# A change to a kernel

A Trainium2 kernel in raw Bass. Each change is traced through the code before it is run; then its result is given, and at the end why.

## The inputs

From the reference program:

~~~python
kernel_name = 'mk_macaron_d1_jaxref_r4_947a31'
_drawn_inputs = setup_inputs
def setup_inputs(seed: int=0):
    np.random.seed(seed)
    _w = jnp.asarray
    def _L0_attn_setup():
        import jax, jax.numpy as jnp
        import numpy as np
        H = 32
        HKV = 8
        D = 1024
        HD = D // H
        S = 256
        MASK_OUT = 0.9
        MIN_REMAIN = 128
        THETA = 10000.0
        def rope_tables(seq_len, hd):
            inv_freq = 1.0 / THETA ** (jnp.arange(0, hd, 2, dtype=jnp.float32) / hd)
            t = jnp.arange(seq_len, dtype=jnp.float32)
            freqs = jnp.outer(t, inv_freq)
            emb = jnp.concatenate([freqs, freqs], axis=-1)
            return (jnp.cos(emb), jnp.sin(emb))
        def rotate_half(x):
            x1, x2 = jnp.split(x, 2, axis=-1)
            return jnp.concatenate([-x2, x1], axis=-1)
        def apply_rope(x, cos, sin):
            return x * cos + rotate_half(x) * sin
        key = jax.random.key(seed)
        k0, k1, k2, k3, k4 = jax.random.split(key, 5)
        hidden_states = jax.random.normal(k0, (1, S, D), jnp.float32)
        Wq = jax.random.normal(k1, (D, D), jnp.float32) * 0.02
        Wk = jax.random.normal(k2, (HKV * HD, D), jnp.float32) * 0.02
        Wv = jax.random.normal(k3, (HKV * HD, D), jnp.float32) * 0.02
        Wo = jax.random.normal(k4, (D, D), jnp.float32) * 0.02
        return {'hidden_states': hidden_states, 'Wq': Wq, 'Wk': Wk, 'Wv': Wv, 'Wo': Wo}
    _L0_attn_in = _L0_attn_setup()
    def _L0_ffn_setup():
        import jax, jax.numpy as jnp
        import numpy as np
        K_TOP = 8
        key = jax.random.key(seed)
        k1, k2, k3 = jax.random.split(key, 3)
        B, S, H, E = (4, 1024, 1024, 64)
        hidden_states = jax.random.normal(k1, (B, S, H), dtype=jnp.float32)
        router_weight = jax.random.normal(k2, (E, H), dtype=jnp.float32)
        router_bias = jnp.zeros((E,), dtype=jnp.float32)
        expert_bias = jax.random.normal(k3, (E, H), dtype=jnp.float32) * 0.1
        return {'hidden_states': hidden_states, 'router_weight': router_weight, 'router_bias': router_bias, 'expert_bias': expert_bias}
    _L0_ffn_in = _L0_ffn_setup()
    _d = {'L0_attn_hidden_states': _L0_attn_in['hidden_states'], 'L0_attn_Wq': _L0_attn_in['Wq'], 'L0_attn_Wk': _L0_attn_in['Wk'], 'L0_attn_Wv': _L0_attn_in['Wv'], 'L0_attn_Wo': _L0_attn_in['Wo'], 'L0_ffn_router_weight': _L0_ffn_in['router_weight'], 'L0_ffn_router_bias': _L0_ffn_in['router_bias'], 'L0_ffn_expert_bias': _L0_ffn_in['expert_bias']}
    _x0 = _d['L0_attn_hidden_states']
    _d['L0_attn_hidden_states'] = jax.random.normal(jax.random.fold_in(jax.random.key(seed), 1), (1, 2048, 1024), dtype=_x0.dtype)
    del _x0
    return _d
def setup_inputs(seed=0):
    import zlib
    import numpy as np
    out = dict(_drawn_inputs(seed))
    spreads = {'L0_ffn_router_bias': (0.0, 0.8)}
    factors = {'L0_attn_Wq': 2.863, 'L0_attn_Wk': 2.668}
    for name, (base, spread) in spreads.items():
        noise = np.random.default_rng([zlib.crc32(name.encode()), seed]).standard_normal(out[name].shape)
        drawn = base * np.exp(spread * noise) if base else spread * noise
        out[name] = jnp.asarray(drawn.astype(out[name].dtype))
    for name, factor in factors.items():
        out[name] = (out[name] * factor).astype(out[name].dtype)
    return out
~~~

## The kernel

This version passes the check below. Parts that the changes do not touch are left out, as marked.

~~~python
from contextlib import ExitStack
import math
import numpy as np
import concourse.bass as bass
from concourse import mybir
ALU = mybir.AluOpType
ACT = mybir.ActivationFunctionType
AX = mybir.AxisListType
F32 = mybir.dt.float32
BF16 = mybir.dt.bfloat16
I32 = mybir.dt.int32
P = 128
S, D = 2048, 1024
H, HKV, HD = 32, 8, 32
REP = H // HKV
E, TOP = 64, 8
KEEP = max(min(S, 128), S - int(S * 0.9))
THETA = 10000.0
EPS = 1e-5
SCALE = float(np.float32(1.0) / np.sqrt(np.float32(HD)))
TILES = S // P
DC = D // P
QK = (H + HKV) * HD
QKC = QK // P
QKV = QK + HKV * HD
PARTS = 3
VW = HD + 1
BANK = 512
MASKED = -2.0 ** 124
OPEN = -2.0 ** 123
WINDOW = 7
(TAB_Z, TAB_SLOPE, TAB_K, TAB_COUNT, TAB_OPEN, TAB_INVN, TABS) = range(7)
ORDER = list(range(1, TILES, 2)) + list(range(TILES - 2, -1, -2))
U = 2
def normal_point(p):
    lo, hi = -8.0, 8.0
    for _ in range(60):
        z = (lo + hi) / 2
        lo, hi = (z, hi) if 0.5 * (1 + math.erf(z / math.sqrt(2))) < p else (lo, z)
    return z
def shape_constants():
    inv = (np.float32(1.0) / np.float32(THETA) ** (np.arange(0, HD, 2, dtype=np.float32) / np.float32(HD)))
# ... lines 43 to 62 left out
    steps = np.tile(np.concatenate([np.tile(np.arange(8), REP), np.tile(np.arange(1, 9), REP)]), (P, 1)).astype(np.float32)
    return {"rope": rope, "tab": tab, "eye": eye, "future": future, "steps": steps}
def ffn_vector(nc, dve, link, t, sm, b):
    for j in range(2):
# ... lines 67 to 93 left out
def bank2(psum, first, width=2 * BANK):
    return psum[:, first:first + 4, :].rearrange("p b n -> p (b n)")[:, 0:width]
def ffn_tensor(nc, pe, t, sm, b):
    transpose8(nc, pe, t, sm["xn"], t + 1, b, 4 * t, sm["xT"])
# ... lines 98 to 112 left out
    yield
def transpose8(nc, pe, t, ready, count, b, bank, done):
    pe.wait_ge(ready, count)
    for c in range(DC):
        last = nc.tensor.transpose(b.psum[:, bank + c // 4, (c % 4) * P:(c % 4 + 1) * P],
                                   b.xn[:, t, c * P:(c + 1) * P], b.eye[:, :])
    last.then_inc(done, 1)
def ffn_scalar(nc, act, t, sm, b):
    act.wait_ge(sm["xT"], t + 1)
    copy_xT(nc, t, b, 4 * t, sm["xTcopy"])
    yield
    act.wait_ge(sm["negmax"], t + 1)
    nc.scalar.activation(b.e64[:, t, :], b.psum[:, 4 * t + 2, 0:E], ACT.Exp, bias=b.small[:, t, 0:1],
                         accum_out=b.small[:, t, 1:2]).then_inc(sm["expd"], 1)
    yield
    act.wait_ge(sm["mixT"], t + 1)
    nc.scalar.activation(b.mixT[:, t, :], b.psum[0:E, 4 * t + 3, 0:P], ACT.Copy).then_inc(sm["mixTcopy"], 1)
    yield
def copy_xT(nc, t, b, bank, done):
    for j in range(2):
        nc.scalar.activation(b.xT[:, t, 4 * j:4 * j + 4, :].rearrange("p c n -> p (c n)"),
                             b.psum[:, bank + j, :], ACT.Copy).then_inc(done, 1)
def rstd_pool(nc, pool, t, var, count, done, b):
    plink = b.plink
    pool.wait_ge(var, count)
    v, r, a = b.pw[:, t, 0:1], b.pw[:, t, 1:2], b.pw[:, t, 2:3]
    plink(nc.gpsimd.tensor_scalar(v, b.mv[:, t, 1:2], EPS, None, ALU.add))
    plink(nc.gpsimd.tensor_tensor(r, v, b.mhalf[:, 0:1], ALU.pow))
    plink(nc.gpsimd.tensor_tensor(a, r, r, ALU.mult))
    plink(nc.gpsimd.tensor_tensor(a, a, v, ALU.mult))
    plink(nc.gpsimd.tensor_scalar(a, a, -0.5, 1.5, ALU.mult, ALU.add))
    nc.gpsimd.tensor_tensor(b.rstd[:, t, 0:1], r, a, ALU.mult).then_inc(done, 1)
def interleave(parts):
    parts = list(parts)
    while parts:
        parts = [p for p in parts if next(p, "end") != "end"]
def flat(x):
    return x.rearrange("p c n -> p (c n)")
class Names:
    pass
def semaphores(nc, ctx, names, prefix):
    return {n: ctx.enter_context(nc.semaphore(f"{prefix}_{n}")) for n in names.split()}
def clear(nc, sems):
    nc.all_engine_barrier()
    for s in sems:
        nc.gpsimd.sem_clear(s)
    nc.all_engine_barrier()
def linker(engine, sem):
    count = [0]
    def link(ins):
        count[0] += 1
        ins.then_inc(sem, 1)
        engine.wait_ge(sem, count[0])
    return link
def ffn_buffers(nc, ctx, b, phase):
    sb = lambda n, s, d=F32: ctx.enter_context(nc.sbuf_tensor(f"{phase}_{n}", s, d))
# ... lines 169 to 181 left out
FFN_SEMS = "x bn var rstd xn xT xTcopy logits negmax expd mix mixT mixTcopy mixed x1 vchain pchain out "
def phase_a(nc, b, x_dram, dram):
    with ExitStack() as ctx:
        sb = lambda n, s, d=F32: ctx.enter_context(nc.sbuf_tensor(n, s, d))
# ... lines 186 to 203 left out
            def _(sp):
                sp.dma_start(wqkv[:, :, :], dram["wqkv"].rearrange("(c p) n -> p c n", p=P)).then_inc(su["w"], 16)
                sp.dma_start(b.router[:, :, :], dram["router"].rearrange("(c p) e -> p c e", p=P)).then_inc(su["w"], 16)
                sp.dma_start(b.ebias[:, :], dram["ebias"]).then_inc(su["w"], 16)
                sp.dma_start(b.rbias[:, :], dram["rbias"]).then_inc(su["w"], 16)
                sp.dma_start(b.eye[:, :], dram["eye"]).then_inc(su["w"], 16)
                sp.dma_start(b.future[:, :], dram["future"]).then_inc(su["w"], 16)
                sp.dma_start(b.steps[:, :], dram["steps"]).then_inc(su["w"], 16)
                sp.dma_start(b.tab[:, :, :], dram["tab"].rearrange("(t p) c -> p t c", p=P)).then_inc(su["w"], 16)
                sp.wait_ge(su["w"], 8 * 16)
            @block.vector
            def _(dve):
                nc.vector.memset(b.ones[:, :], 1.0)
                nc.vector.memset(b.mhalf[:, :], -0.5)
                nc.vector.memset(b.minus[:, :], -1.0)
                nc.vector.memset(moments[:, :, :, :], 0.0)
                nc.vector.memset(b.v_all[:, :, :, :], 1.0)
                nc.vector.memset(k1[:, :, :, :], 1.0).then_inc(su["fill"], 1)
                dve.wait_ge(su["w"], 8 * 16)
                nc.vector.tensor_copy(b.eye16[:, :], b.eye[:, :])
                nc.vector.tensor_copy(b.future16[:, :], b.future[:, :])
        with nc.Fori(0, TILES // U) as it, ExitStack() as ctx2:
            sm = semaphores(nc, ctx2, FFN_SEMS + "tabs x1out var2 rstd2 h hT hTcopy qkv cosd sind vcopy rot qkT "
                            "qkTcopy kk mom momsum y prod sums guess high left middle low deviation", "a")
            loaded = [ctx2.enter_context(nc.semaphore(f"a_load{t}")) for t in range(U)]
            with nc.Block() as block:
                @block.sync
                def _(sp):
                    for t in range(U):
                        rows = bass.ds((it * U + t) * P, P)
                        sp.dma_start(b.x[:, t, :], x_dram[rows, :]).then_inc(loaded[t], 16)
                        sp.dma_start(rope[:, t, :], dram["rope"][rows, :]).then_inc(loaded[t], 16)
                        sp.dma_start(tab[:, t, :], dram["tab"][rows, :]).then_inc(loaded[t], 16)
                    for t in range(U):
                        rows = bass.ds((it * U + t) * P, P)
                        sp.wait_ge(sm["x1"], t + 1)
                        sp.dma_start(dram["x1"][rows, :], b.x[:, t, :]).then_inc(sm["x1out"], 16)
                    for t in range(U):
                        for part, done in enumerate(("high", "middle", "low")):
                            sp.wait_ge(sm[done], (3 * t + 3) if part == 0 else t + 1)
                            for r in range(REP):
                                sp.dma_start(dram["qk_parts"][part, it * U + t, :, r::REP, :],
                                             parts[r * HD:(r + 1) * HD, t, part, :, :]).then_inc(sm["out"], 16)
                    sp.wait_ge(sm["x1out"], 16 * U)
                    sp.wait_ge(sm["out"], 16 * U * PARTS * REP)
                @block.tensor
                def _(pe):
                    def tile(t):
                        yield from ffn_tensor(nc, pe, t, sm, b)
                        transpose8(nc, pe, t, sm["h"], t + 1, b, 4 * t + 2, sm["hT"])
                        yield
                        pe.wait_ge(sm["hTcopy"], 2 * t + 2)
                        pe.wait_ge(sm["x1"], t + 1)
                        for c in range(DC):
                            for j in range(QKV // BANK):
                                last = nc.tensor.matmul(b.psum[:, 4 * t + j, :], b.xT[:, t, c, :],
                                                        wqkv[:, c, j * BANK:(j + 1) * BANK],
                                                        start=(c == 0), stop=(c == DC - 1))
                        last.then_inc(sm["qkv"], 1)
                        yield
                        pe.wait_ge(sm["rot"], t + 1)
                        pe.wait_ge(sm["vcopy"], t + 1)
                        for c in range(QKC):
                            last = nc.tensor.transpose(
                                b.psum[:, 4 * t + c // 4, (c % 4) * P:(c % 4 + 1) * P],
                                qk[:, t, 4 * c:4 * c + 4, :].rearrange("p h d -> p (h d)"), b.eye[:, :])
                        last.then_inc(sm["qkT"], 1)
                        yield
                        pe.wait_ge(sm["kk"], t + 1)
                        for g in range(HKV):
                            last = nc.tensor.matmul(b.psum[:, 4 * t + 3, g * VW:(g + 1) * VW],
                                                    krep[:, t, g, :, :].rearrange("p r d -> p (r d)"),
                                                    k1[:, t, g, :], start=True, stop=True)
                        last.then_inc(sm["mom"], 1)
                        yield
                        pe.wait_ge(sm["momsum"], t + 1)
                        pe.wait_ge(sm["qkTcopy"], 3 * t + 3)
                        for g in range(HKV):
                            for r in range(REP):
                                q = slice(r * HD, (r + 1) * HD)
                                last = nc.tensor.matmul(b.psum[:, 4 * t + r, g * VW:(g + 1) * VW], qkT[q, t, g, :],
                                                        moments[q, t, g, :], start=True, stop=True)
                        last.then_inc(sm["y"], 1)
                        yield
                    interleave(tile(t) for t in range(U))
                @block.scalar
                def _(act):
                    def tile(t):
                        yield from ffn_scalar(nc, act, t, sm, b)
                        act.wait_ge(sm["hT"], t + 1)
                        act.wait_ge(sm["logits"], t + 1)
                        copy_xT(nc, t, b, 4 * t + 2, sm["hTcopy"])
                        yield
                        act.wait_ge(sm["qkv"], t + 1)
                        act.wait_ge(sm["sind"], 3 * t + 3)
                        nc.scalar.activation(b.v_all[:, it * U + t, :, 0:HD],
                                             b.psum[:, 4 * t + 2, 256:512].rearrange("p (g d) -> p g d", g=HKV),
                                             ACT.Copy).then_inc(sm["vcopy"], 1)
                        yield
                        act.wait_ge(sm["qkT"], t + 1)
                        for j, c in enumerate((0, 4, 8)):
                            w = min(4, QKC - c)
                            nc.scalar.activation(qkT[:, t, c:c + w, :].rearrange("p c n -> p (c n)"),
                                                 b.psum[:, 4 * t + j, 0:w * P], ACT.Copy).then_inc(sm["qkTcopy"], 1)
                            nc.scalar.activation(parts[:, t, 0, c:c + w, :].rearrange("p c n -> p (c n)"),
                                                 b.psum[:, 4 * t + j, 0:w * P], ACT.Copy).then_inc(sm["high"], 1)
                        yield
                        act.wait_ge(sm["left"], t + 1)
                        nc.scalar.activation(flat(parts[:, t, 1, :, :]), flat(left[:, t, :, :]), ACT.Copy)\
                            .then_inc(sm["middle"], 1)
                        yield
                    interleave(tile(t) for t in range(U))
                @block.gpsimd
                def _(pool):
                    b.plink = plink = linker(pool, sm["pchain"])
                    def tile(t):
                        rstd_pool(nc, pool, t, sm["var"], t + 1, sm["rstd"], b)
                        yield
                        pool.wait_ge(sm["xn"], t + 1)
                        rstd_pool(nc, pool, t, sm["var2"], t + 1, sm["rstd2"], b)
                        yield
                        pool.wait_ge(sm["rot"], t + 1)
                        for r in range(REP):
                            nc.gpsimd.tensor_copy(krep[:, t, :, r, :], qk[:, t, H:, :])
                        nc.gpsimd.tensor_copy(k1[:, t, :, 0:HD], qk[:, t, H:, :]).then_inc(sm["kk"], 1)
                        yield
                        pool.wait_ge(sm["deviation"], t + 1)
                        mean, sq, t0, sl = (gs[:, t, j, :] for j in range(4))
                        col = lambda c: tab[:, t, c:c + 1]
                        plink(nc.gpsimd.tensor_scalar(t0, sq, col(TAB_Z), None, ALU.mult))
                        plink(nc.gpsimd.tensor_tensor(t0, t0, mean, ALU.add))
                        plink(nc.gpsimd.tensor_scalar(t0, t0, col(TAB_OPEN), None, ALU.add))
                        plink(nc.gpsimd.tensor_scalar(sl, sq, col(TAB_SLOPE), None, ALU.mult))
                        nc.gpsimd.tensor_copy(b.t_all[:, it * U + t, :], t0)
                        nc.gpsimd.tensor_copy(b.slope_all[:, it * U + t, :], sl).then_inc(sm["guess"], 1)
                        yield
                    interleave(tile(t) for t in range(U))
                @block.vector
                def _(dve):
                    link = linker(dve, sm["vchain"])
                    def tile(t):
# ... lines 345 to 374 left out
                        yield
                        dve.wait_ge(sm["high"], 3 * t + 3)
                        nc.vector.tensor_tensor(flat(left[:, t, :, :]), flat(qkT[:, t, :, :]),
                                                flat(parts[:, t, 0, :, :]), ALU.subtract).then_inc(sm["left"], 1)
                        yield
                        dve.wait_ge(sm["middle"], t + 1)
                        nc.vector.tensor_tensor(flat(parts[:, t, 2, :, :]), flat(left[:, t, :, :]),
                                                flat(parts[:, t, 1, :, :]), ALU.subtract).then_inc(sm["low"], 1)
                        dve.wait_ge(sm["mom"], t + 1)
                        if t:
# ... lines 385 to 418 left out
                    interleave(tile(t) for t in range(U))
            clear(nc, [*sm.values(), *loaded])
def phase_c(nc, b, dram, out):
    with ExitStack() as ctx:
        sb = lambda n, s, d=F32: ctx.enter_context(nc.sbuf_tensor(n, s, d))
# ... lines 424 to 428 left out
            def _(sp):
                sp.dma_start(wo[:, :, :], dram["wo"].rearrange("(c p) n -> p c n", p=P)).then_inc(su["w"], 16)
                sp.wait_ge(su["w"], 16)
        with nc.Fori(0, TILES // U) as it, ExitStack() as ctx2:
            sm = semaphores(nc, ctx2, FFN_SEMS + "aT aTcopy proj xsum", "c")
            loaded = [ctx2.enter_context(nc.semaphore(f"c_load{t}")) for t in range(U)]
            with nc.Block() as block:
                @block.sync
                def _(sp):
                    for t in range(U):
                        rows = bass.ds((it * U + t) * P, P)
                        sp.dma_start(b.xn[:, t, :], dram["attn"][rows, :]).then_inc(loaded[t], 16)
                        sp.dma_start(b.x[:, t, :], dram["x1"][rows, :]).then_inc(loaded[t], 16)
                    for t in range(U):
                        rows = bass.ds((it * U + t) * P, P)
                        sp.wait_ge(sm["x1"], t + 1)
                        sp.dma_start(out[rows, :], b.x[:, t, :]).then_inc(sm["out"], 16)
                    sp.wait_ge(sm["out"], 16 * U)
                @block.tensor
                def _(pe):
                    def tile(t):
                        transpose8(nc, pe, t, loaded[t], 32, b, 4 * t + 2, sm["aT"])
                        yield
                        pe.wait_ge(sm["aTcopy"], 2 * t + 2)
                        for c in range(DC):
                            for j in range(2):
                                last = nc.tensor.matmul(b.psum[:, 4 * t + j, :], b.xT[:, t, c, :],
                                                        wo[:, c, j * BANK:(j + 1) * BANK],
                                                        start=(c == 0), stop=(c == DC - 1))
                        last.then_inc(sm["proj"], 1)
                        yield
                        yield from ffn_tensor(nc, pe, t, sm, b)
                    interleave(tile(t) for t in range(U))
                @block.scalar
                def _(act):
                    def tile(t):
                        act.wait_ge(sm["aT"], t + 1)
                        copy_xT(nc, t, b, 4 * t + 2, sm["aTcopy"])
                        yield
                        act.wait_ge(sm["proj"], t + 1)
                        yield from ffn_scalar(nc, act, t, sm, b)
                    interleave(tile(t) for t in range(U))
                @block.gpsimd
                def _(pool):
                    b.plink = linker(pool, sm["pchain"])
                    def tile(t):
                        rstd_pool(nc, pool, t, sm["var"], t + 1, sm["rstd"], b)
                        yield
                    interleave(tile(t) for t in range(U))
                @block.vector
                def _(dve):
                    link = linker(dve, sm["vchain"])
                    def tile(t):
                        dve.wait_ge(loaded[t], 32)
                        dve.wait_ge(sm["proj"], t + 1)
                        link(nc.vector.tensor_tensor(b.x[:, t, :], b.x[:, t, :], bank2(b.psum, 4 * t), ALU.add))
                        yield
                        yield from ffn_vector(nc, dve, link, t, sm, b)
                    interleave(tile(t) for t in range(U))
            clear(nc, [*sm.values(), *loaded])
def uses_of_slots():
    return [(p, h, c, min(2 * BANK, P * (i + 1) - 2 * BANK * c))
            for p, i in enumerate(ORDER) for h in range(REP) for c in range(-(-P * (i + 1) // (2 * BANK)))]
Q_ROWS = ((0, 0, 1, 1), (0, 2, 1, 2))
K_ROWS = ((0, 1, 0, 1), (2, 0, 2, 1))
def phase_b(nc, b, dram):
    uses = uses_of_slots()
    evacuated = {}
    for n, (p, h, c, w) in enumerate(uses):
        evacuated[p, h] = n + 1
    chunks = [-(-P * (i + 1) // (2 * BANK)) for i in ORDER]
    blocks_before = [sum(ORDER[q] + 1 for q in range(p)) for p in range(TILES + 1)]
    full = P * TILES
    with ExitStack() as ctx:
        sb = lambda n, s, d=F32: ctx.enter_context(nc.sbuf_tensor(n, s, d))
        q_sb = sb("q_sb", [P, 2, 2, REP, P], BF16)
        k_sb = sb("k_sb", [P, 2, TILES, P], BF16)
        v_sb = sb("v_sb", [P, TILES, VW])
        tg = sb("tg", [P, TILES, REP])
        slg = sb("slg", [P, TILES, REP])
        sc = sb("sc", [P, 3, REP, S])
        ex = sb("ex", [P, REP, S])
        keys = sb("keys", [P, S])
        junk = sb("junk", [P, 2, S], BF16)
        passed = sb("passed", [P, S], BF16)
        pT = sb("pT", [P, 3, REP * P])
        mx = sb("mx", [P, 3, 2, REP])
        nmx = sb("nmx", [P, 2, REP])
        sgn = sb("sgn", [P, 2, 3, REP])
        tt = sb("tt", [P, 2, 4, REP])
        dd = sb("dd", [P, 2, 3, REP])
        pw = sb("pw_b", [P, 8, REP])
        cnt = sb("cnt", [P, 2, REP])
        d = sb("d", [P, REP])
        js = sb("js", [P, 6, REP])
        sel = sb("sel", [P, 2, REP, 8])
        dirn = sb("dirn", [P, REP], I32)
        flip = sb("flip", [P, REP], I32)
        near = sb("near", [P, REP, 8])
        pick = sb("pick", [P, 2, REP, 8])
        dk = sb("dk", [P, 2, REP])
        gap = sb("gap", [P, 4, REP])
        bad = sb("bad", [P, REP])
        badh = sb("badh", [1, REP], I32)
        rec = sb("rec", [P, 2, REP])
        o_sb = sb("o_sb", [P, 2, REP, HD])
        fb = sb("fb", [P, 8])
        fbi = sb("fbi", [P, 8], I32)
        psum = b.psum
        def slot(n):
            return bank2(psum, 2 * (n % 2))
        def width(p):
            return P * (ORDER[p] + 1)
        def wide(x):
            return x.rearrange("p (h o) -> p h o", o=1).broadcast_to([P, REP, 8])
        def mine(p, h):
            nb = ORDER[p] + 1
            return range(nb * h // REP, nb * (h + 1) // REP)
        with nc.Fori(0, HKV) as g, ExitStack() as ctx2:
            sm = semaphores(nc, ctx2, "k vt s evac nmx t1 t2 t3 expd vchain pchain dist thr sel prob pT "
                            "pTcopy pv bad badsum norm junk", "b")
            loaded = [ctx2.enter_context(nc.semaphore(f"b_q{n}")) for n in range(2)]
            written = [ctx2.enter_context(nc.semaphore(f"b_written{n}")) for n in range(2)]
            with nc.Block() as block:
                def store(sp, p):
                    sp.wait_ge(sm["norm"], p + 1)
                    sp.dma_start(dram["attn"][ORDER[p] * P:(ORDER[p] + 1) * P, bass.ds(g * P, P)],
                                 o_sb[:, p % 2, :, :].rearrange("p h d -> p (h d)")).then_inc(written[p % 2], 16)
                @block.sync
                def _(sp):
                    parts = dram["qk_parts"]
                    def load_q(p):
                        if p >= 2:
                            sp.wait_ge(sm["s"], evacuated[p - 2, REP - 1])
                        for m in range(2):
                            for r in range(4):
                                sp.dma_start(q_sb[r * HD:(r + 1) * HD, p % 2, m, :, :],
                                             parts[Q_ROWS[m][r], ORDER[p], :, bass.ds(g * REP, REP), :])\
                                    .then_inc(loaded[p % 2], 16)
                    for m in range(2):
                        for r in range(4):
                            sp.dma_start(k_sb[r * HD:(r + 1) * HD, m, :, :],
                                         parts[K_ROWS[m][r], :, :, bass.ds(g + H, 1), :]
                                         .rearrange("t d o s -> d t (o s)")).then_inc(sm["k"], 16)
                    load_q(0)
                    load_q(1)
                    for p, i in enumerate(ORDER):
                        if p + 2 < TILES:
                            load_q(p + 2)
                        if p:
                            store(sp, p - 1)
                    store(sp, TILES - 1)
                    for w in written:
                        sp.wait_ge(w, 16 * TILES // 2)
                @block.tensor
                def _(pe):
                    pe.wait_ge(sm["k"], 16 * 8)
                    pe.wait_ge(sm["vt"], 3)
                    def scores(p, h):
                        if h == 0:
                            pe.wait_ge(loaded[p % 2], 16 * 8 * (p // 2 + 1))
                        for n, (pp, hh, c, w) in enumerate(uses):
                            if (pp, hh) != (p, h):
                                continue
                            if n >= 2:
                                pe.wait_ge(sm["evac"], n - 1)
                            for j in range(0, w, BANK):
                                wj = min(BANK, w - j)
                                col = c * 2 * BANK + j
                                diag = col + wj == width(p)
                                for m in range(2):
                                    last = nc.tensor.matmul(slot(n)[:, j:j + wj], q_sb[:, p % 2, m, h, :],
                                                            flat(k_sb[:, m, :, :])[:, col:col + wj],
                                                            start=(m == 0), stop=(m == 1 and not diag))
                                if diag:
                                    last = nc.tensor.matmul(slot(n)[:, j + wj - P:j + wj], b.eye16[:, :],
                                                            b.future16[:, :], start=False, stop=True)
                            last.then_inc(sm["s"], 1)
                    def flags(p):
                        pe.wait_ge(sm["bad"], p + 1)
                        nc.tensor.matmul(psum[0:1, 7, 256:256 + REP], b.ones[:, 0:1], bad[:, :],
                                         start=True, stop=True).then_inc(sm["badsum"], 1)
                    def turn(p, kb):
                        n = blocks_before[p] + kb
                        if n >= 2:
                            pe.wait_ge(sm["pTcopy"], n - 1)
                        for h in range(REP):
                            last = nc.tensor.transpose(psum[:, 4 + n % 2, h * P:(h + 1) * P],
                                                       sc[:, p % 3, h, kb * P:(kb + 1) * P], b.eye[:, :])
                        last.then_inc(sm["pT"], 1)
                    def product(p, kb):
                        n = blocks_before[p] + kb
                        pe.wait_ge(sm["pTcopy"], n + 1)
                        if kb == 0 and p:
                            pe.wait_ge(sm["norm"], p)
                        for h in range(REP):
                            last = nc.tensor.matmul(psum[:, 6, h * VW:(h + 1) * VW],
                                                    pT[:, n % 3, h * P:(h + 1) * P], v_sb[:, kb, :],
                                                    start=(kb == 0 and h == 0), stop=(kb == ORDER[p]),
                                                    skip_group_check=True)
                        last.then_inc(sm["pv"], 1)
                    for p in range(TILES + 2):
                        for h in range(REP):
                            if p < TILES:
                                scores(p, h)
                            if p >= 2:
                                if h == 0:
                                    pe.wait_ge(sm["prob"], REP * (p - 1))
                                for kb in mine(p - 2, h):
                                    turn(p - 2, kb)
                                    if kb:
                                        product(p - 2, kb - 1)
                        if p >= 2:
                            product(p - 2, ORDER[p - 2])
                        if 1 <= p <= TILES and ORDER[p - 1]:
                            flags(p - 1)
                @block.scalar
                def _(act):
                    signs = [0]
                    def count(p, h, k, t):
                        n = signs[0]
                        signs[0] += 1
                        if n >= 2:
                            act.wait_ge(sm["junk"], n - 1)
                        w = width(p)
                        nc.scalar.activation(junk[:, n % 2, 0:w], sc[:, p % 3, h, 0:w], ACT.Sign, bias=t, scale=-1.0,
                                             accum_out=sgn[:, p % 2, k, h:h + 1]).then_inc(sm["junk"], 1)
                    def exponentials(p, heads):
                        if heads[0] == 0:
                            act.wait_ge(sm["nmx"], p + 1)
                            if p:
                                act.wait_ge(sm["prob"], REP * p)
                        for h in heads:
                            w = width(p)
                            nc.scalar.activation(ex[:, h, 0:w], sc[:, p % 3, h, 0:w], ACT.Exp,
                                                 bias=nmx[:, p % 2, h:h + 1], scale=SCALE).then_inc(sm["expd"], 1)
                    def copies(p, h):
                        for kb in mine(p, h):
                            n = blocks_before[p] + kb
                            act.wait_ge(sm["pT"], n + 1)
                            if n >= 3:
                                act.wait_ge(sm["pv"], n - 2)
                            nc.scalar.activation(pT[:, n % 3, :], psum[:, 4 + n % 2, :], ACT.Copy)\
                                .then_inc(sm["pTcopy"], 1)
                    for p in range(TILES + 2):
                        new = p < TILES and ORDER[p]
                        for h in range(REP):
                            if new:
                                act.wait_ge(sm["evac"], evacuated[p, h])
                                if h == 0:
                                    act.wait_ge(sm["vt"], 3)
                                count(p, h, 0, tg[:, ORDER[p], h:h + 1])
                            if p >= 2:
                                copies(p - 2, h)
                        if 1 <= p <= TILES:
                            exponentials(p - 1, (0, 1))
                        if new:
                            act.wait_ge(sm["t1"], p + 1)
                            for h in range(REP):
                                count(p, h, 1, tt[:, p % 2, 0, h:h + 1])
                        if 1 <= p <= TILES:
                            exponentials(p - 1, (2, 3))
                        if new:
                            act.wait_ge(sm["t2"], p + 1)
                            for h in range(REP):
                                count(p, h, 2, tt[:, p % 2, 1, h:h + 1])
                @block.gpsimd
                def _(pool):
                    link = linker(pool, sm["pchain"])
                    gp = nc.gpsimd
                    gp.tensor_copy(v_sb[:, :, :], b.v_all[:, :, g, :]).then_inc(sm["vt"], 1)
                    gp.tensor_copy(tg[:, :, :], b.t_all[:, :, bass.ds(g * REP, REP)]).then_inc(sm["vt"], 1)
                    gp.tensor_copy(slg[:, :, :], b.slope_all[:, :, bass.ds(g * REP, REP)]).then_inc(sm["vt"], 1)
                    pool.wait_ge(sm["vt"], 3)
                    def update(p, k, done):
                        i = ORDER[p]
                        before = tg[:, i, :] if k == 0 else tt[:, p % 2, k - 1, :]
                        dist = dd[:, p % 2, k, :]
                        st = slg[:, i, :]
                        gate, move, den, s, lo = (pw[:, j, :] for j in range(5))
                        link(gp.tensor_scalar(dist, sgn[:, p % 2, k, :], -0.5, b.tab[:, i, TAB_COUNT:TAB_COUNT + 1],
                                              ALU.mult, ALU.add))
                        link(gp.tensor_tensor(gate, dist, dist, ALU.mult))
                        link(gp.tensor_scalar(gate, gate, (WINDOW - 0.4) ** 2, None, ALU.is_gt))
                        if k == 0:
                            link(gp.tensor_tensor(move, dist, st, ALU.mult))
                        else:
                            older = tg[:, i, :] if k == 1 else tt[:, p % 2, k - 2, :]
                            link(gp.tensor_tensor(den, dd[:, p % 2, k - 1, :], dist, ALU.subtract))
                            link(gp.tensor_tensor(s, before, older, ALU.subtract))
                            link(gp.tensor_tensor(s, s, den, ALU.mult))
                            link(gp.tensor_tensor(den, den, den, ALU.mult))
                            link(gp.tensor_scalar(den, den, 0.25, None, ALU.max))
                            link(gp.tensor_scalar(lo, st, 1e-30, None, ALU.max))
                            link(gp.tensor_tensor(den, den, lo, ALU.mult))
                            link(gp.tensor_tensor(den, den, b.minus[:, :], ALU.pow))
                            link(gp.tensor_tensor(s, s, den, ALU.mult))
                            link(gp.tensor_scalar(s, s, 0.5, 2.0, ALU.max, ALU.min))
                            link(gp.tensor_tensor(s, s, st, ALU.mult))
                            link(gp.tensor_tensor(move, dist, s, ALU.mult))
                        link(gp.tensor_tensor(move, move, gate, ALU.mult))
                        gp.tensor_tensor(tt[:, p % 2, k, :], before, move, ALU.add).then_inc(done, 1)
                    def selectors(p):
                        pool.wait_ge(sm["dist"], p + 1)
                        if p:
                            pool.wait_ge(sm["sel"], 2 * p)
                        a, j1, j2, nz, x = (js[:, j, :] for j in range(5))
                        steps = [b.steps[:, m * REP * 8:(m + 1) * REP * 8].rearrange("p (h o) -> p h o", h=REP)
# ... lines 737 to 751 left out
                    for p in range(TILES + 1):
                        if p < TILES:
# ... lines 754 to 756 left out
                            gp.tensor_scalar(nmx[:, p % 2, :], mx[:, p % 3, chunks[p] - 1, :], -SCALE, None,
                                             ALU.mult).then_inc(sm["nmx"], 1)
                        new = p < TILES and ORDER[p]
                        if new:
                            if p >= 2:
                                pool.wait_ge(sm["thr"], p - 1)
                            rounds += REP
                            pool.wait_ge(sm["junk"], rounds)
                            update(p, 0, sm["t1"])
                        if p and ORDER[p - 1]:
                            selectors(p - 1)
                        if new:
                            for k, done in ((1, sm["t2"]), (2, sm["t3"])):
                                rounds += REP
                                pool.wait_ge(sm["junk"], rounds)
                                update(p, k, done)
                @block.vector
                def _(dve):
# ... lines 775 to 777 left out
                    def evacuate(p, h):
                        for n, (pp, hh, c, w) in enumerate(uses):
                            if (pp, hh) != (p, h):
                                continue
                            dve.wait_ge(sm["s"], n + 1)
                            if p >= 3 and h == 0 and c == 0:
                                dve.wait_ge(sm["nmx"], p - 2)
                                dve.wait_ge(sm["pT"], blocks_before[p - 2])
                            if c:
                                dve.wait_ge(sm["evac"], n)
                            v.tensor_scalar(sc[:, p % 3, h, c * 2 * BANK:c * 2 * BANK + w], slot(n)[:, 0:w], 0.0,
                                            mx[:, p % 3, 0, h:h + 1] if c else None, ALU.add, ALU.max,
                                            accum_out=mx[:, p % 3, c, h:h + 1]).then_inc(sm["evac"], 1)
                    def count(p, h):
                        if h == 0:
                            dve.wait_ge(sm["t3"], p + 1)
                        w = width(p)
                        link(v.tensor_scalar(passed[:, 0:w], sc[:, p % 3, h, 0:w], tt[:, p % 2, 2, h:h + 1],
                                             None, ALU.is_ge, ALU.add, accum_out=cnt[:, p % 2, h:h + 1]))
                    def select(p):
                        i, w = ORDER[p], width(p)
                        t3 = tt[:, p % 2, 2, :]
                        kt = b.tab[:, i, TAB_K:TAB_K + 1]
                        if p:
# ... lines 802 to 835 left out
                        link(v.scalar_tensor_tensor(g3, g0, -0.25, kth, ALU.mult, ALU.add))
                        link(v.tensor_tensor(tt[:, p % 2, 3, :], t3, g3, ALU.add))
                    def fall_back(p):
                        i, w = ORDER[p], width(p)
                        kt = b.tab[:, i, TAB_K:TAB_K + 1]
                        dve.wait_ge(sm["badsum"], p + 1)
                        link(v.tensor_copy(badh[:, :], psum[0:1, 7, 256:256 + REP]))
                        dve.wait_ge(sm["expd"], REP * p + REP)
                        c, pos, cgt, r = (fb[:, j:j + 1] for j in range(4))
                        cur, bit, cand, sign, mask, one = (fbi[:, j:j + 1] for j in range(6))
                        z0, z1 = passed[:, 0:w], keys[:, 0:w]
                        for h in range(REP):
                            rows_bad = dve.value_load(badh[0:1, h:h + 1], min_val=0, max_val=P)
                            with dve.If(rows_bad > 0):
                                def then(ins):
                                    dve.drain()
                                s = sc[:, p % 3, h, 0:w]
                                dve.drain()
                                then(v.memset(bit, 1 << 30))
                                then(v.tensor_scalar(z0, s, 0.0, None, ALU.is_ge, ALU.add, accum_out=c))
                                then(v.tensor_scalar(pos, c, kt, None, ALU.is_ge))
                                then(v.tensor_scalar(one, c, kt, None, ALU.is_lt))
                                then(v.tensor_scalar(sign, one, 31, None, ALU.logical_shift_left))
                                then(v.tensor_copy(cur, sign))
                                with dve.Fori(0, 31) as _:
                                    then(v.tensor_tensor(cand, cur, bit, ALU.bitwise_or))
                                    then(v.tensor_scalar(z0, s, cand.bitcast(F32), None, ALU.is_ge, ALU.add, accum_out=c))
                                    then(v.tensor_scalar(mask, c, kt, pos, ALU.is_ge, ALU.is_equal))
                                    then(v.tensor_scalar(mask, mask, 31, 31, ALU.logical_shift_left,
                                                         ALU.arith_shift_right))
                                    then(v.tensor_tensor(mask, mask, bit, ALU.bitwise_and))
                                    then(v.tensor_tensor(cur, cur, mask, ALU.bitwise_or))
                                    then(v.tensor_scalar(bit, bit, 1, None, ALU.logical_shift_right))
                                then(v.tensor_tensor(cand, cur, one, ALU.add))
                                t = cand.bitcast(F32)
                                then(v.tensor_scalar(z0, s, t, None, ALU.is_gt, ALU.add, accum_out=cgt))
                                then(v.tensor_scalar(r, cgt, -1.0, kt, ALU.mult, ALU.add))
                                then(v.tensor_scalar(z0, s, t, None, ALU.is_equal))
                                then(v.tensor_tensor_scan(z1, z0, z0, 0.0, ALU.add, ALU.max))
                                then(v.scalar_tensor_tensor(z1, z1, r, z0, ALU.is_gt, ALU.mult))
                                then(v.scalar_tensor_tensor(s, z1, MASKED, s, ALU.mult, ALU.add))
                                then(v.tensor_copy(tt[:, p % 2, 3, h:h + 1], t))
                        link(v.memset(fb[:, 7:8], 0.0))
                    def probabilities(p):
                        w = width(p)
                        for h in range(REP):
                            dve.wait_ge(sm["expd"], REP * p + h + 1)
                            thr = tt[:, p % 2, 3, h:h + 1] if ORDER[p] else b.tab[:, 0, TAB_OPEN:TAB_OPEN + 1]
                            s = sc[:, p % 3, h, 0:w]
                            v.scalar_tensor_tensor(s, s, thr, ex[:, h, 0:w], ALU.is_ge, ALU.mult)\
                                .then_inc(sm["prob"], 1)
                        if ORDER[p]:
                            v.memset(fb[:, 6:7], 0.0).then_inc(sm["thr"], 1)
                    def normalise(p):
                        dve.wait_ge(sm["pv"], blocks_before[p + 1])
                        acc = psum[:, 6, 0:REP * VW].rearrange("p (h d) -> p h d", h=REP)
                        link(v.reciprocal(rec[:, p % 2, :], acc[:, :, HD]))
                        if p >= 2:
                            dve.wait_ge(written[p % 2], 16 * (p // 2))
                        v.tensor_tensor(o_sb[:, p % 2, :, :], acc[:, :, 0:HD],
                                        rec[:, p % 2, :].rearrange("p (h o) -> p h o", o=1).broadcast_to([P, REP, HD]),
                                        ALU.mult).then_inc(sm["norm"], 1)
                    for p in range(TILES + 2):
                        for h in range(REP):
                            if p < TILES:
                                evacuate(p, h)
                            if 1 <= p <= TILES and ORDER[p - 1]:
                                count(p - 1, h)
                        if 1 <= p <= TILES:
                            if ORDER[p - 1]:
                                select(p - 1)
                                fall_back(p - 1)
                            probabilities(p - 1)
                        if p >= 2:
                            normalise(p - 2)
            clear(nc, [*sm.values(), *loaded, *written])
def build(nc, x, out, dram):
    with ExitStack() as ctx:
        sb = lambda n, s, d=F32: ctx.enter_context(nc.sbuf_tensor(n, s, d))
        for name, shape in (("x1", (S, D)), ("attn", (S, D))):
            dram[name] = nc.dram_tensor(f"scratch_{name}", shape, F32, kind="Internal").ap()
        dram["qk_parts"] = nc.dram_tensor("scratch_qk_parts", (PARTS, TILES, HD, H + HKV, P), BF16, kind="Internal").ap()
        b = Names()
        b.psum = ctx.enter_context(nc.psum_tensor("banks", [P, 8, BANK], F32))
        b.eye = sb("eye", [P, P])
        b.future = sb("future", [P, P])
        b.steps = sb("steps", [P, 2 * REP * 8])
        b.tab = sb("tab", [P, TILES, TABS])
        b.eye16 = sb("eye16", [P, P], BF16)
        b.future16 = sb("future16", [P, P], BF16)
        b.ones = sb("ones", [P, P])
        b.mhalf = sb("mhalf", [P, 1])
        b.minus = sb("minus", [P, REP])
        b.router = sb("router", [P, DC, E])
        b.rbias = sb("rbias", [1, E])
        b.ebias = sb("ebias", [E, D])
        b.v_all = sb("v_all", [P, TILES, HKV, VW])
        b.t_all = sb("t_all", [P, TILES, H])
        b.slope_all = sb("slope_all", [P, TILES, H])
        phase_a(nc, b, x, dram)
        phase_b(nc, b, dram)
        phase_c(nc, b, dram, out)
def kernel(**inputs):
    import concourse.bacc as bacc
    from concourse.bass_utils import run_bass_kernel_spmd as run
    x = np.ascontiguousarray(inputs["L0_attn_hidden_states"]).reshape(S, D)
    arrays = {
        "x": x,
        "wqkv": np.ascontiguousarray(np.concatenate(
            [np.asarray(inputs[n]) for n in ("L0_attn_Wq", "L0_attn_Wk", "L0_attn_Wv")], 0).T),
        "wo": np.ascontiguousarray(np.asarray(inputs["L0_attn_Wo"]).T),
        "router": np.ascontiguousarray(np.asarray(inputs["L0_ffn_router_weight"]).T),
        "rbias": np.ascontiguousarray(inputs["L0_ffn_router_bias"]).reshape(1, E),
        "ebias": np.ascontiguousarray(inputs["L0_ffn_expert_bias"]),
        **shape_constants(),
    }
    nc = bacc.Bacc("TRN2", target_bir_lowering=False, num_devices=1)
    dram = {n: nc.dram_tensor(f"in_{n}", a.shape, F32, kind="ExternalInput").ap() for n, a in arrays.items()}
    out = nc.dram_tensor("out", (S, D), F32, kind="ExternalOutput").ap()
    build(nc, dram["x"], out, dram)
    r = run(nc, [{f"in_{n}": a for n, a in arrays.items()}], core_ids=[0])
    return np.asarray(r.results[0]["out"]).reshape(1, S, D)
~~~

## The check

Each version is built for the chip and then run in the instruction-level simulator with its race detector on. The run must end, and the outputs must be finite and agree with the reference within bounds. A version can fail by a data race, a semaphore race, a deadlock, NaN or inf, wrong values, a read of memory that it has not written, or a refusal by the build. The simulator fills memory that was never written with NaN and refuses most reads of bytes that still belong to an earlier tile.

## Change 1, to the kernel above

~~~diff
--- before.py
+++ after.py
@@ -489,6 +489,7 @@
 def uses_of_slots():
     return [(p, h, c, min(2 * BANK, P * (i + 1) - 2 * BANK * c))
             for p, i in enumerate(ORDER) for h in range(REP) for c in range(-(-P * (i + 1) // (2 * BANK)))]
+AMONG = 0.4
 Q_ROWS = ((0, 0, 1, 1), (0, 2, 1, 2))
 K_ROWS = ((0, 1, 0, 1), (2, 0, 2, 1))
 def phase_b(nc, b, dram):
@@ -541,9 +542,9 @@
             return P * (ORDER[p] + 1)
         def wide(x):
             return x.rearrange("p (h o) -> p h o", o=1).broadcast_to([P, REP, 8])
-        def mine(p, h):
+        def share(p, low, high):
             nb = ORDER[p] + 1
-            return range(nb * h // REP, nb * (h + 1) // REP)
+            return range(round(nb * low), round(nb * high))
         with nc.Fori(0, HKV) as g, ExitStack() as ctx2:
             sm = semaphores(nc, ctx2, "k vt s evac nmx t1 t2 t3 expd vchain pchain dist thr sel prob pT "
                             "pTcopy pv bad badsum norm junk", "b")
@@ -627,6 +628,11 @@
                                                     start=(kb == 0 and h == 0), stop=(kb == ORDER[p]),
                                                     skip_group_check=True)
                         last.then_inc(sm["pv"], 1)
+                    def values(p, blocks):
+                        for kb in blocks:
+                            turn(p, kb)
+                            if kb:
+                                product(p, kb - 1)
                     for p in range(TILES + 2):
                         for h in range(REP):
                             if p < TILES:
@@ -634,11 +640,9 @@
                             if p >= 2:
                                 if h == 0:
                                     pe.wait_ge(sm["prob"], REP * (p - 1))
-                                for kb in mine(p - 2, h):
-                                    turn(p - 2, kb)
-                                    if kb:
-                                        product(p - 2, kb - 1)
+                                values(p - 2, share(p - 2, AMONG * h / REP, AMONG * (h + 1) / REP))
                         if p >= 2:
+                            values(p - 2, share(p - 2, AMONG, 1))
                             product(p - 2, ORDER[p - 2])
                         if 1 <= p <= TILES and ORDER[p - 1]:
                             flags(p - 1)
@@ -662,8 +666,10 @@
                             w = width(p)
                             nc.scalar.activation(ex[:, h, 0:w], sc[:, p % 3, h, 0:w], ACT.Exp,
                                                  bias=nmx[:, p % 2, h:h + 1], scale=SCALE).then_inc(sm["expd"], 1)
-                    def copies(p, h):
-                        for kb in mine(p, h):
+                    def copies(p, low, high):
+                        if p < 0:
+                            return
+                        for kb in share(p, low, high):
                             n = blocks_before[p] + kb
                             act.wait_ge(sm["pT"], n + 1)
                             if n >= 3:
@@ -678,20 +684,21 @@
                                 if h == 0:
                                     act.wait_ge(sm["vt"], 3)
                                 count(p, h, 0, tg[:, ORDER[p], h:h + 1])
-                            if p >= 2:
-                                copies(p - 2, h)
-                        if 1 <= p <= TILES:
-                            exponentials(p - 1, (0, 1))
-                        if new:
-                            act.wait_ge(sm["t1"], p + 1)
+                            copies(p - 2, AMONG * h / REP, AMONG * (h + 1) / REP)
+                        n = 0
+                        for k in (1, 2):
+                            for h in (2 * k - 2, 2 * k - 1):
+                                if 1 <= p <= TILES:
+                                    exponentials(p - 1, (h,))
+                                copies(p - 2, AMONG + (1 - AMONG) * n / 12, AMONG + (1 - AMONG) * (n + 1) / 12)
+                                n += 1
                             for h in range(REP):
-                                count(p, h, 1, tt[:, p % 2, 0, h:h + 1])
-                        if 1 <= p <= TILES:
-                            exponentials(p - 1, (2, 3))
-                        if new:
-                            act.wait_ge(sm["t2"], p + 1)
-                            for h in range(REP):
-                                count(p, h, 2, tt[:, p % 2, 1, h:h + 1])
+                                if new:
+                                    if h == 0:
+                                        act.wait_ge(sm[f"t{k}"], p + 1)
+                                    count(p, h, k, tt[:, p % 2, k - 1, h:h + 1])
+                                copies(p - 2, AMONG + (1 - AMONG) * n / 12, AMONG + (1 - AMONG) * (n + 1) / 12)
+                                n += 1
                 @block.gpsimd
                 def _(pool):
                     link = linker(pool, sm["pchain"])
@@ -899,6 +906,8 @@
                         for h in range(REP):
                             if p < TILES:
                                 evacuate(p, h)
+                            if h == 0 and p >= 3:
+                                normalise(p - 3)
                             if 1 <= p <= TILES and ORDER[p - 1]:
                                 count(p - 1, h)
                         if 1 <= p <= TILES:
@@ -906,8 +915,7 @@
                                 select(p - 1)
                                 fall_back(p - 1)
                             probabilities(p - 1)
-                        if p >= 2:
-                            normalise(p - 2)
+                    normalise(TILES - 1)
             clear(nc, [*sm.values(), *loaded, *written])
 def build(nc, x, out, dram):
     with ExitStack() as ctx:
~~~

### Trace

1. Hunks in order.
- `AMONG = 0.4`: a new module constant.
- `mine(p, h)` becomes `share(p, low, high)`, a block range between two rounded fractions of `nb`.
- PE: new `values(p, blocks)` does `turn` then `product(kb - 1)`; touches banks 4, 5, 6, `pTcopy`, `pT`, `norm`, `pv`.
- PE loop: 40 % of the blocks are shared among the four heads, the rest run after the head loop, before the last product.
- ACT `copies(p, low, high)`: returns for `p < 0`; touches `pT[n % 3]`, banks 4 and 5.
- ACT loop: exponentials one head at a time, tail copies spread over 12 steps among exponentials and counts.
- DVE: `normalise(p - 3)` after `evacuate(p, 0)`; the end-of-trip `normalise(p - 2)` is gone; `normalise(TILES - 1)` after the loop. Touches bank 6, `rec`, `o_sb`, `norm`, `written`.

2. Do PE and ACT cover the same blocks, once each, in order? Head boundaries use the same expression, `AMONG * h / REP`, on both sides, so rounding agrees, halves included. For h=3 the upper bound is 0.4*4/4, scaling by powers of two, exactly 0.4. The PE tail starts at `AMONG`; ACT's first tail bound is 0.4 + 0.6*0/12 = 0.4. Each later low repeats the previous high's expression. The last is 0.4 + 0.6*12/12, 1.0 or within an ulp of it; `round(nb * ...)` gives `nb`. For nb=16: head boundaries 0, 2, 3, 5, 6; tail 6..15. For nb=2: 0, 0, 0, 1, 1 (0.8 rounds to 1 at h=3, 0.6 rounds to 1 at h=2), then block 1 in the tail. For nb=1: all in the tail. Every block once, ascending.

3. Does the 12-step count come out, and is `n` clobbered? Each k has two exponential steps and four count steps: 6, twice is 12. `copies` and `count` assign their own local `n`. Heads: k=1 gives 0, 1; k=2 gives 2, 3. The names `t1` and `t2` exist in `sm`. Steps still advance where `new` is false, so p=16 and p=17 copy everything.

4. Exponentials now come with one head per call. `if heads[0] == 0:` waits for `nmx` and `prob` only in the head-0 call. That wait is `REP * p`, all four heads of the previous p, so heads 1 to 3 of `ex` are also free, ACT being strict FIFO for its queue. The t1 and t2 waits run at h == 0 under `new`, before the first count of that k. Junk slots advance through the same `count` in the same order, so Pool's `rounds` remain right.

5. Overwriting `nmx[p % 2]`: could Pool write while ACT still reads it for p-2? Lines 754 to 756 are left out. The printed chain already orders it: exponentials(p-2) for heads 2 and 3 are issued in ACT trip p-1 before the k=2 counts of p-1, whose `junk` Pool awaited for `update(p - 1, 2)`. That relative order is kept. Index 14 has ORDER 2, so the chain exists up to p=15.

6. Bank 6: who writes and reads it when? `product(q, 0)` waits `norm` ≥ q, that is, normalise(q-1). normalise(q) waits `pv` ≥ `blocks_before[q + 1]`, all products of q. So reads lie strictly between the last product of q and the first of q+1; only `product` writes bank 6, and `flags` is in bank 7. PSUM collisions go by bank × quadrant in the Trainium skill's PSUM page; the two engines remain separated by semaphores fired at completion.

7. Does the later normalise stall PE for ever? Trip 3: PE runs scores(3,0), then values of p=1; `product(1, 0)` waits norm ≥ 1. DVE trip 3 runs evacuate(3,0), which needs scores(3,0) (already issued), `nmx` ≥ 1, `pT` ≥ blocks_before[1] = 2, from PE trip 2. Then normalise(0) waits pv ≥ 2, from the end of PE trip 2. It proceeds. Scores(p,0) with two chunks need only evacuations of the previous p, so PE does not need anything beyond normalise(p-3). Middle trip 8: normalise(5) after evacuate(8,0), product(6,0) waits norm ≥ 6. Same shape. Placed after evacuate(p,0) and before `count(p - 1, 0)`, it needs neither `t3` nor ACT trip p.

8. Ends. Trip 16: no evacuate, normalise(13) needs PE trip 15. Trip 17: normalise(14) needs PE trip 16, and releases product(15,0), which comes in PE's trip-17 tail. After the loop, normalise(15) waits for all products. Sixteen increments of `norm` result, matching `store(sp, TILES - 1)`.

9. Does SP hold up something now that `norm` comes later? SP trip p issues `load_q(p + 2)` before `store(sp, p - 1)`. That store waits for normalise(p-1), in DVE trip p+2, which needs scores(p+2,0): its q load is already issued. load_q(p+3) follows the store and is needed only by PE trip p+3. For `o_sb`, normalise(p-1) waits for the store of p-3, two SP trips earlier. No cycle. The q slots are still guarded by `s`.

10. Can ACT's tail copies close a cycle through the flags? Trip p: copies(p-2) wait for PE turns, which come before `flags(p - 1)`. Late copies stand behind `t2`, which comes from Pool's update(p,1), behind `selectors(p - 1)`, behind `dist` from DVE's select(p-1). Select precedes `fall_back(p - 1)`, and in the printed lines only fall_back waits for `badsum`. Select and selectors are partly left out; the printed lines show no dependence on `badsum` ahead of `dist`. fall_back also waits for `expd` of head 3, behind k=1 counts (t1, which Pool issues before selectors) and copies whose PE turns and products wait only for `pTcopy` and norm ≥ p-2, given in step 7. No cycle.

11. Head part: ACT share h waits evac(p,h), needing scores(p,h), issued before PE's share h. PE needs copies of kb-1 at most in that share before scores(p,h+1). DVE's `count(p - 1, h)` waits for t3 of p-1, from ACT trip p-1, whose copies are of p-3 and paired with PE trip p-1. The chain moves forward only.

12. Rings: `turn` waits pTcopy ≥ n-1, copies wait pT ≥ n+1 and pv ≥ n-2, product waits pTcopy ≥ n+1. With n=5: bank 5 is reused after copy 3, pT[2] after product 2. All are global indices independent of where the blocks sit. Evacuation of `sc[p % 3]` still waits for all turns of p-3.

13. `rec` and the vchain link: normalise's reciprocal is linked, with wait value equal to the running count; in its new place all earlier links have been awaited, and evacuations use `evac`. The read after write on `rec` is thus awaited, as the Trainium skill's Vector page demands. No space or operand is added.

14. Weighing: no fault found. The riskiest access is the read of bank 6 by the delayed normalise while PE has moved on to the next p; `pe.wait_ge(sm["norm"], p)` under `kb == 0` closes it, and `load_q` ahead of `store` keeps it live. The forecast is a pass, with the unprinted lines of select and selectors as the remaining doubt.

Verdict before the run: it passes the check (chance of passing: 92 in 100).

### Result

The version passed the check.

## Why change 1 passed

A near version deadlocked:

~~~text
DeadlockException: Deadlock detected!
simulate(): machine quiescent with 41 timeline(s) still parked — deadlock:
  core 0 I-11908: parked on SemWait { wait: SyncWait { sync_type: semaphore, id: 168, ant_name: Some("b_norm"), wait_mode: sem_ge_imm, wait_value: Some(7), wait_reg: None }, receive_overhead_ns: 0 }
  core 0 I-2329: parked on SemWait { wait: SyncWait { sync_type: semaphore, id: 168, ant_name: Some("b_norm"), wait_mode: sem_ge_imm, wait_value: Some(7), wait_reg: None }, receive_overhead_ns: 29 }
  core 0 I-3841: parked on SemWait { wait: SyncWait { sync_type: semaphore, id: 151, ant_name: Some("b_evac"), wait_mode: sem_ge_imm, wait_value: So
~~~

From that version to this one:

~~~diff
--- before.py
+++ after.py
@@ -907,5 +907,5 @@
                             if p < TILES:
                                 evacuate(p, h)
-                            if h == 1 and p >= 3:
+                            if h == 0 and p >= 3:
                                 normalise(p - 3)
                             if 1 <= p <= TILES and ORDER[p - 1]:
~~~

The weak point is where `normalise(p - 3)` stands in Vector's trip, since PE's first product of index `p - 2` waits for it. In PE trip 9 the index is 7: `ORDER[7]` is 15, so `nb` is 16 and the first share is `range(0, round(1.6))`, blocks 0 and 1. `values` therefore issues `product(7, 0)` in head 0, before `scores(9, 1)`, and it waits `norm` ≥ 7, that is, for `normalise(6)`.

Here `if h == 0 and p >= 3:` puts `normalise(6)` right behind `evacuate(9, 0)`, whose scores PE issued earlier. In the near version `h == 1` put it behind `evacuate(9, 1)`, which needs `scores(9, 1)`, queued on PE behind the waiting product: a cycle.

The message fits: two waits on `b_norm` for 7, likely PE's product and `store(sp, 6)`, and one on `b_evac`. Index 7 is the first to fail: index 6 has `nb` 14, `round(1.4)` is 1, so its product 0 falls in head 1, after `scores(8, 1)`. The rule comes from the code: in-order queues with a wait before the instruction it needs. The simulator pass says nothing about a chip (not run).

The trace in hindsight. The forecast was right. Step 7 decided it: `product(q, 0)` needs nothing beyond `normalise(p - 3)`, which follows `evacuate(p, 0)`, whose scores are already issued. No step's conclusion is false, but the "wait only for" in step 10 leaves out PE's wait on `prob` for index p-2 and, through the `scores` queued ahead of the turns, `evac`; Vector gives both before `fall_back(p - 1)`, so no cycle follows. Step 7 traced trips 3 and 8 but not trip 9, where the boundaries 0, 2 from step 2 first put `product(7, 0)` in head 0 and leave the placement no later head; its general argument still covers that trip. Step 5 named left-out lines in Pool's loop but rested on the printed chain; step 10 rested partly on left-out lines in `select` and `selectors`, and the pass settles, for the simulator, that no cycle hides there.

To carry over. When work is redistributed over head steps and a release is moved on another engine, find the first index whose earliest share holds the waiting instruction, and check that the release needs nothing queued behind that wait.
